# A change to a kernel

A Trainium2 kernel in raw Bass. Each change is traced through the code before it is run; then its result is given, and at the end why.

## The inputs

From the reference program:

~~~python
kernel_name = 'mk_dlrm_tower_d1_rec_r8_456d15'
~~~

The reference program's inputs, by name, type and shape:

~~~text
dense_ctx: float32 [2048, 16]
ids: int32 [2048, 39]
tbl_0: float32 [1000, 16]
tbl_1: float32 [1000, 16]
tbl_2: float32 [12500, 16]
tbl_3: float32 [1000, 16]
tbl_4: float32 [12500, 16]
tbl_5: float32 [1250, 16]
tbl_6: float32 [1000, 16]
tbl_7: float32 [12500, 16]
tbl_8: float32 [1000, 16]
tbl_9: float32 [125000, 16]
tbl_10: float32 [125000, 16]
tbl_11: float32 [12500, 16]
tbl_12: float32 [12500, 16]
tbl_13: float32 [125000, 16]
tbl_14: float32 [125000, 16]
tbl_15: float32 [125000, 16]
tbl_16: float32 [1250, 16]
tbl_17: float32 [1000, 16]
tbl_18: float32 [12500, 16]
tbl_19: float32 [12500, 16]
tbl_20: float32 [1000, 16]
tbl_21: float32 [1250, 16]
tbl_22: float32 [125000, 16]
tbl_23: float32 [1250, 16]
tbl_24: float32 [1250, 16]
tbl_25: float32 [12500, 16]
tbl_26: float32 [1000, 16]
tbl_27: float32 [125000, 16]
tbl_28: float32 [125000, 16]
tbl_29: float32 [1000, 16]
tbl_30: float32 [125000, 16]
tbl_31: float32 [125000, 16]
tbl_32: float32 [1250, 16]
tbl_33: float32 [1250, 16]
tbl_34: float32 [1000, 16]
tbl_35: float32 [125000, 16]
tbl_36: float32 [1000, 16]
tbl_37: float32 [125000, 16]
tbl_38: float32 [1000, 16]
W_top1: float32 [208, 512]
b_top1: float32 [512]
W_top2: float32 [512, 256]
b_top2: float32 [256]
W_top3: float32 [256, 1]
L0_rec_W0: float32 [128, 1521]
L0_rec_b0: float32 [128]
L0_rec_W1: float32 [128, 2496]
L0_rec_b1: float32 [128]
~~~

## The kernel

This version passes the check below. Lines that stand in the diff are not repeated here, as marked.

~~~python
from collections import namedtuple
from contextlib import ExitStack
import concourse.bass as bass
import numpy as np
from concourse import mybir
F32 = mybir.dt.float32
F32R = mybir.dt.float32r
I32 = mybir.dt.int32
ALU = mybir.AluOpType
ACT = mybir.ActivationFunctionType
AX_X = mybir.AxisListType.X
P = 128
B, F, D = 2048, 39, 16
H1, OUT = 64, 128
TILES = B // P
HALVES = 2
DH = D // HALVES
COLS = P * DH
BANK = 512
NBANK = COLS // BANK
GROUPS = 3
P0 = GROUPS * F
SHIFT_BASE_STEP = [(0, 0), (35, 5), (4, 22), (0, 5), (28, 0)]
NX = len(SHIFT_BASE_STEP)
XROWS = max(b + s * (GROUPS - 1) for b, s in SHIFT_BASE_STEP) + F
# ... lines 26 to 34 stand in the diff
TILES_PER_Q = TILES // QB
Count = namedtuple("Count", "units plains splits")
def size(steps):
    splits = sum(split is not None for split, _ in steps)
# ... lines 39 to 44 stand in the diff
L1_EVEN = plus(C0, C0)
L0_EVEN = L1_LAST = plus(C0, C0, C1)
L1_ODD = plus(C0, C0, C1, C0)
PER_TILE = plus(C0, C0, C1, C1)
assert PER_TILE.plains % NPLAIN == 0 and PER_TILE.splits % NSPLIT == 0
# ... lines 50 to 56 stand in the diff
                       wt1, bt1, wt2, bt2, wt3, ident, out):
    with ExitStack() as ctx:
        def sb(name, shape, dt=F32):
            return ctx.enter_context(nc.sbuf_tensor(name, shape, dt))
        def ps(name, shape):
            return ctx.enter_context(nc.psum_tensor(name, shape, F32))
        def sem(name):
            return ctx.enter_context(nc.semaphore(name))
        x_dram = nc.dram_tensor("x_rows", [TILES, HALVES, XROWS, COLS], F32, kind="Internal").ap()
        y_dram = nc.dram_tensor("y_rows", [TILES, HALVES, H1, COLS], F32, kind="Internal").ap()
        ident_sb = sb("ident_sb", [P, P])
        ids_now = sb("ids_now", [P, F], I32)
        emb = sb("emb", [P, F * D])
        x_stage = sb("x_stage", [P, COLS])
        x_tiles = sb("x_tiles", [P0, NX, COLS])
        s_tiles = sb("s_tiles", [P, HALVES, RX, COLS])
        t_tiles = sb("t_tiles", [P, HALVES, RY, COLS])
        plain_ring = sb("plain_ring", [P, NPLAIN, 2, COLS])
# ... lines 75 to 82 stand in the diff
        w1_sb = sb("w1_sb", [P, len(PLAIN1), OUT])
        w1_high = sb("w1_high", [P, len(SPLIT1), OUT], F32R)
        w1_low = sb("w1_low", [P, len(SPLIT1), OUT], F32R)
        b0_sb = sb("b0_sb", [P, 1])
        b1_sb = sb("b1_sb", [P, 1])
        feat_a = sb("feat_a", [P, B])
        feat_b = sb("feat_b", [P, B])
        wt3_sb = sb("wt3_sb", [P, M2])
        bt1_sb = sb("bt1_sb", [P, M1])
        bt2_sb = sb("bt2_sb", [P, M2])
        w0_plain_in = plain_ring[0:P0, 0, :, :].rearrange("p a c -> p (a c)")[:, 0:2 * len(PLAIN0) * OUT]
# ... lines 94 to 106 stand in the diff
        head_banks = [acc[:, q * BANK:(q + 1) * BANK]
                      for acc in (ps_x[:, 0, :], ps_x[:, 1, :], ps_0, ps_1) for q in range(2)]
        consts_in = sem("consts_in")
        ids_in = sem("ids_in")
        gathered = sem("gathered")
        gather_begun = sem("gather_begun")
        transpose_begun = sem("transpose_begun")
        weights_summed = sem("weights_summed")
        weights_high = sem("weights_high")
        weights_split = sem("weights_split")
        feat_zeroed = sem("feat_zeroed")
        dense_in = sem("dense_in")
        x_transposed = sem("x_transposed")
        x_staged = sem("x_staged")
        x_written = [sem(f"x_written{h}") for h in range(HALVES)]
        x_loaded = [sem(f"x_loaded{j}") for j in range(NX)]
        s_loaded = [[sem(f"s_loaded{h}_{k}") for k in range(RX)] for h in range(HALVES)]
        t_loaded = [[sem(f"t_loaded{h}_{j}") for j in range(RY)] for h in range(HALVES)]
        y_written = [sem(f"y_written{h}") for h in range(HALVES)]
        units_formed = sem("units_formed")
        highs_formed = sem("highs_formed")
        lows_formed = sem("lows_formed")
        plains_used = sem("plains_used")
        splits_used = sem("splits_used")
        l0_evacuated = sem("l0_evacuated")
        l1_evacuated = sem("l1_evacuated")
        reduced0 = sem("reduced0")
        reduced1 = sem("reduced1")
        head_weights_in = sem("head_weights_in")
        h1_summed = sem("h1_summed")
        h1_ready = sem("h1_ready")
        h2_summed = sem("h2_summed")
        h2_ready = sem("h2_ready")
        y_summed = sem("y_summed")
        y_ready = sem("y_ready")
        y_out = sem("y_out")
        consts = ((ident_sb, ident), (w0_plain_in, w0_plain), (w0_split_in, w0_split), (b0_sb, b0),
                  (w1_split_in, w1_split), (w1_sb, w1_plain), (b1_sb, b1), (wt3_sb, wt3), (bt1_sb, bt1),
                  (bt2_sb, bt2))
        CONSTS_LANDED = 16 * len(consts)
        block = ctx.enter_context(nc.Block())
        def x_view(i, h, j):
            base, step = SHIFT_BASE_STEP[j]
            rows = x_dram[i, h]
            return bass.AP(rows.tensor, rows.offset + base * COLS, [[COLS, F], [step * COLS, GROUPS], [1, COLS]])
        def s_view(i, h, k):
            rows = x_dram[i, h]
            return bass.AP(rows.tensor, rows.offset + k * COLS, [[0, UY], [RX * COLS, VX], [1, COLS]])
        def t_view(i, h, j):
            rows = y_dram[i, h]
            return bass.AP(rows.tensor, rows.offset + j * COLS, [[RY * COLS, UY], [0, VX], [1, COLS]])
        @block.sync
        def _(sp):
            for dst, src in consts:
                sp.dma_start(dst[:], src).then_inc(consts_in, 16)
            sp.wait_ge(feat_zeroed, 1)
            sp.dma_start(feat_b[0:D, :], dense_t).then_inc(dense_in, 16)
            def write_x(i):
                for h in range(HALVES):
                    sp.wait_ge(x_staged, 2 * i + h + 1)
                    for at, count in COPIES:
                        sp.dma_start(x_dram[i, h, at:at + count], x_stage[h * 64:h * 64 + count, :])\
                            .then_inc(x_written[h], 16)
            def load_x(i, h):
                sp.wait_ge(x_written[h], 16 * len(COPIES) * (i + 1))
                for j in (2, 0, 1, 4, 3):
                    sp.dma_start(x_tiles[:, j, :], x_view(i, h, j)).then_inc(x_loaded[j], 16)
            def load_s(i, h, turn=None):
                for k in range(RX):
                    if turn is not None:
                        sp.wait_ge(units_formed, turn.units + 2 * (k + 1))
# ... lines 178 to 184 stand in the diff
                    sp.dma_start(t_tiles[:, h, j, :], t_view(i, h, j)).then_inc(t_loaded[h][j], 16)
            write_x(0)
            load_x(0, 0)
            load_s(0, 0)
            sp.wait_ge(units_formed, C0.units)
            load_x(0, 1)
            write_y(0, 0)
            load_t(0, 0)
            load_s(0, 1)
            write_y(0, 1)
            load_t(0, 1)
            with sp.Fori(0, TILES - 1) as i:
                write_x(i + 1)
                sp.wait_ge(units_formed, before(i, L1_EVEN).units)
                load_x(i + 1, 0)
                load_s(i + 1, 0, before(i, L1_EVEN))
                write_y(i + 1, 0)
                load_t(i + 1, 0)
                sp.wait_ge(units_formed, before(i, L1_ODD).units)
                load_x(i + 1, 1)
                load_s(i + 1, 1, before(i, L1_ODD))
                write_y(i + 1, 1)
                load_t(i + 1, 1)
            sp.wait_ge(units_formed, before(TILES - 1, L1_LAST).units)
            sp.dma_start(wt1_sb, wt1).then_inc(head_weights_in, 16)
            sp.dma_start(wt2_sb, wt2).then_inc(head_weights_in, 16)
            sp.wait_ge(y_ready, QB)
            sp.dma_start(out.rearrange("b o -> o b"), y_sb).then_inc(y_out, 16)
            sp.wait_ge(y_out, 16)
        @block.gpsimd
        def _(pool):
            def gather(i):
                pool.dma_start(ids_now[:], ids[i]).then_inc(ids_in, 16)
                pool.wait_ge(ids_in, (i + 1) * 16)
                pool.sem_inc(gather_begun, 1)
                for f in range(F):
                    nc.gpsimd.indirect_dma_start(
                        out=emb[:, f * D:(f + 1) * D], out_offset=None, in_=tables[f],
                        in_offset=bass.IndirectOffsetOnAxis(ap=ids_now[:, f:f + 1], axis=0),
                    ).then_inc(gathered, 16)
            gather(0)
            with pool.Fori(1, TILES) as i:
                pool.wait_ge(gathered, i * (16 * F))
                pool.wait_ge(x_transposed, i * HALVES)
                gather(i)
        @block.tensor
        def _(pe):
            emb_v = emb[:].rearrange("p (f d) -> p f d", d=D)
            def transpose_x(i):
                pe.wait_ge(gathered, (i + 1) * (16 * F))
                pe.sem_inc(transpose_begun, 1)
                for h in range(HALVES):
                    for d in range(DH):
# ... lines 238 to 280 stand in the diff
            layer0(0, PROLOGUE)
            with pe.Fori(0, TILES - 1) as i:
                pe.wait_ge(l0_evacuated, i * HALVES + 1)
                layer0(i, L0_ODD)
                pe.wait_ge(x_staged, (i + 1) * HALVES)
                transpose_x(i + 1)
                pe.wait_ge(l1_evacuated, i * HALVES + 1)
                layer1(i, L1_EVEN)
                pe.wait_ge(l0_evacuated, i * HALVES + 2)
                layer0(i, L0_EVEN)
                pe.wait_ge(l1_evacuated, i * HALVES + 2)
                layer1(i, L1_ODD)
            i = TILES - 1
            pe.wait_ge(l0_evacuated, i * HALVES + 1)
            layer0(i, L0_ODD)
            pe.wait_ge(l1_evacuated, i * HALVES + 1)
            layer1(i, L1_EVEN)
            pe.wait_ge(l1_evacuated, i * HALVES + 2)
# ... lines 299 to 306 stand in the diff
                    for kt, feat in enumerate((feat_a, feat_b)):
                        last = nc.tensor.matmul(head_banks[m], wt1_sb[:, kt, m * P:(m + 1) * P], feat[:, cols],
                                                start=(kt == 0), stop=(kt == 1))
                    last.then_inc(h1_summed, 1)
            def head2(q):
                pe.wait_ge(h1_ready, M1 * (q + 1))
                for m in range(M2):
                    if q > 0:
                        pe.wait_ge(h2_ready, M2 * (q - 1) + m + 1)
                    for kt in range(M1):
                        last = nc.tensor.matmul(head_banks[M1 + m], wt2_sb[:, kt, m * P:(m + 1) * P],
                                                h1_sb[:, q % 2, kt, :], start=(kt == 0), stop=(kt == M1 - 1))
                    last.then_inc(h2_summed, 1)
            def head3(q):
                pe.wait_ge(h2_ready, M2 * (q + 1))
                if q == 0:
                    pe.wait_ge(l1_evacuated, TILES * HALVES + 1)
                else:
                    pe.wait_ge(y_ready, q)
                for kt in range(M2):
                    last = nc.tensor.matmul(head_banks[M1 + M2][0:1, :], wt3_sb[:, kt:kt + 1],
                                            h2_sb[:, q % 2, kt, :], start=(kt == 0), stop=(kt == M2 - 1))
                last.then_inc(y_summed, 1)
            pe.wait_ge(dense_in, 16)
            pe.wait_ge(head_weights_in, 32)
            pe.wait_ge(x_staged, TILES * HALVES)
            pe.wait_ge(l0_evacuated, TILES * HALVES)
            for q in range(QB + 2):
                if q < QB:
                    head1(q)
                if 1 <= q <= QB:
                    head2(q - 1)
                if q >= 2:
                    head3(q - 2)
        @block.scalar
        def _(act):
            def stage_x(i):
                for h in range(HALVES):
# ... lines 345 to 380 stand in the diff
            act.wait_ge(weights_summed, 2)
# ... lines 382 to 419 stand in the diff
                for m in range(M1):
                    act.wait_ge(h1_summed, M1 * q + m + 1)
                    nc.scalar.activation(h1_sb[:, q % 2, m, :], head_banks[m], ACT.Relu,
                                         bias=bt1_sb[:, m:m + 1]).then_inc(h1_ready, 1)
            def take2(q):
                if q >= 2:
                    act.wait_ge(y_summed, q - 1)
                for m in range(M2):
                    act.wait_ge(h2_summed, M2 * q + m + 1)
                    nc.scalar.activation(h2_sb[:, q % 2, m, :], head_banks[M1 + m], ACT.Relu,
                                         bias=bt2_sb[:, m:m + 1]).then_inc(h2_ready, 1)
            for q in range(QB + 1):
                if q < QB:
                    take1(q)
                if q >= 1:
                    take2(q - 1)
        @block.vector
        def _(dve):
            def form(out, unit, left, right, done):
                def operand(tiles, indices):
                    if len(set(indices)) == 1:
                        one = tiles[:, indices[0], :].unsqueeze(1)
                        return one if len(indices) == 1 else one.broadcast_to([one.shape[0], 2, COLS])
# ... lines 443 to 449 stand in the diff
                        arrived(split_unit)
                        if not isinstance(done.splits, int) or done.splits + splits >= 1:
                            dve.wait_ge(lows_formed, done.splits + splits)
                        form(split_whole[0:rows], split_unit, left, right, done)
                    arrived(plain_unit)
                    if not isinstance(done.plains, int) or done.plains + plains >= NPLAIN:
                        dve.wait_ge(plains_used, done.plains + (plains + 1 - NPLAIN))
                    form(plain_ring[0:rows, (turn.plains + plains) % NPLAIN], plain_unit, left, right, done)
                    plains += 1
                    if split_unit is not None:
                        n = len(split_unit)
                        slot = (turn.splits + splits) % NSPLIT
                        splits += 1
                        dve.wait_ge(highs_formed, done.splits + splits)
# ... lines 464 to 471 stand in the diff
                    for j in sorted({j for pair in unit for j in pair} - waited):
# ... lines 473 to 479 stand in the diff
                        if ("s", k) not in waited:
                            dve.wait_ge(s_loaded[h][k], (i + 1) * 16)
                        if ("t", j) not in waited:
# ... lines 483 to 504 stand in the diff
            nc.vector.tensor_tensor(w0_split_in[:, 0], w0_split_in[:, 0], w0_split_in[:, 1],
                                    ALU.add).then_inc(weights_summed, 1)
            dve.wait_ge(weights_high, 1)
            nc.vector.tensor_tensor(w1_low[:], w1_split_in, w1_high[:].bitcast(F32), ALU.subtract)\
                .then_inc(weights_split, 1)
            dve.wait_ge(weights_high, 2)
            nc.vector.tensor_tensor(w0_low[:], w0_split_in[:, 0], w0_high[:].bitcast(F32), ALU.subtract)\
# ... lines 512 to 527 stand in the diff
                                      head_banks[M1 + M2][0:1, :]).then_inc(y_ready, 1)
def shifts(j, r):
    base, step = SHIFT_BASE_STEP[j]
    return [(r + base + step * g) % F for g in range(GROUPS)]
def layer0_rows():
    pairs = PLAIN0 + SPLIT0
    forward = np.full((P0, len(pairs)), -1)
    backward = np.full((P0, len(pairs)), -1)
    seen = set()
    for n, (a, b) in enumerate(pairs):
        for r in range(F):
            for g, (h, m) in enumerate(zip(shifts(a, r), shifts(b, r))):
                if (min(h, m), max(h, m)) in seen:
                    continue
                seen.add((min(h, m), max(h, m)))
                forward[r * GROUPS + g, n] = h * F + m
                if h != m:
                    backward[r * GROUPS + g, n] = m * F + h
    assert len(seen) == F * (F + 1) // 2
    return forward, backward
def layer1_rows():
    pairs = PLAIN1 + SPLIT1
    place = np.full((P, len(pairs)), -1)
    for p in range(P):
        u, v = divmod(p, VX)
        for n, (k, j) in enumerate(pairs):
            if RX * v + k < F:
                place[p, n] = (RY * u + j) * F + RX * v + k
    return place
def rows_or_zero(w, place):
    laid = np.zeros(place.shape + (w.shape[0],), w.dtype)
    laid[place >= 0] = w.T[place[place >= 0]]
    return laid
def kernel(**inputs):
    import concourse.bacc as bacc
    from concourse.bass_utils import run_bass_kernel_spmd
    a = {name: np.asarray(x) for name, x in inputs.items()}
    forward, backward = layer0_rows()
    w0 = np.stack([rows_or_zero(a["L0_rec_W0"], place) for place in (forward, backward)], axis=1)
    w1 = rows_or_zero(a["L0_rec_W1"], layer1_rows())
    w_top1 = np.zeros((P, 2, HID1), a["W_top1"].dtype)
    w_top1[:, 0] = a["W_top1"][H1:H1 + OUT]
    w_top1[0:D, 1] = a["W_top1"][H1 + OUT:]
    w_top1[H1:, 1] = a["W_top1"][0:H1]
    arrays = {
        "dense_t": a["dense_ctx"].T,
        "ids": a["ids"].reshape(TILES, P, F),
        "w0_plain": w0[:, :, :len(PLAIN0)],
        "w0_split": w0[:, :, len(PLAIN0):],
        "b0": a["L0_rec_b0"].reshape(P, 1),
        "w1_plain": w1[:, :len(PLAIN1)],
        "w1_split": w1[:, len(PLAIN1):],
        "b1": a["L0_rec_b1"].reshape(P, 1),
        "wt1": w_top1,
        "bt1": a["b_top1"].reshape(M1, P).T,
        "wt2": a["W_top2"].reshape(M1, P, HID2).transpose(1, 0, 2),
        "bt2": a["b_top2"].reshape(M2, P).T,
        "wt3": a["W_top3"].reshape(M2, P).T,
        "ident": np.eye(P, dtype=np.float32),
    }
    arrays |= {f"tbl_{f}": a[f"tbl_{f}"] for f in range(F)}
    arrays = {f"in_{name}": np.ascontiguousarray(x) for name, x in arrays.items()}
    nc = bacc.Bacc("TRN2", target_bir_lowering=False, num_devices=1)
    aps = {name: nc.dram_tensor(name, x.shape, mybir.dt.from_np(x.dtype), kind="ExternalInput").ap()
           for name, x in arrays.items()}
    out = nc.dram_tensor("out_y", (B, 1), F32, kind="ExternalOutput").ap()
    names = ("dense_t", "ids", "w0_plain", "w0_split", "b0", "w1_plain", "w1_split", "b1", "wt1", "bt1", "wt2", "bt2", "wt3", "ident")
    interaction_kernel(nc, tables=[aps[f"in_tbl_{f}"] for f in range(F)], out=out,
                       **{name: aps[f"in_{name}"] for name in names})
    result = run_bass_kernel_spmd(nc, [arrays], core_ids=[0])
    return result.results[0]["out_y"]
~~~

## The check

Each version is built for the chip and then run in the instruction-level simulator with its race detector on. The run must end, and the outputs must be finite and agree with the reference within bounds. A version can fail by a data race, a semaphore race, a deadlock, NaN or inf, wrong values, a read of memory that it has not written, or a refusal by the build. The simulator fills memory that was never written with NaN and refuses most reads of bytes that still belong to an earlier tile.

## Change 1, to the kernel above

~~~diff
--- before.py
+++ after.py
@@ -26,9 +26,16 @@
 COPIES = [(at, min(F, XROWS - at)) for at in range(0, XROWS, F)]
 RY, RX, UY, VX = 4, 5, 16, 8
 STEPS0 = [(None, [(0, 2), (1, 2)]), (None, [(1, 4), (2, 4)]), ([(3, 4)], [(0, 1), (0, 3)])]
-STEPS1 = [([(k, 0), (k, 1)], [(k, 2), (k, 3)]) for k in range(RX)]
-REDUCE_AT = 2
+def steps1(split_at):
+    steps = []
+    for k in range(RX):
+        first, second = [(k, 0), (k, 1)], [(k, 2), (k, 3)]
+        steps += [(first, second)] if k in split_at else [(None, first), (None, second)]
+    return steps
+STEPS1 = steps1((0, 1, 3, 4))
+REDUCE_AT = 1
 NPLAIN = NSPLIT = 2
+AHEAD = 1
 HID1, HID2 = 512, 256
 M1, M2 = HID1 // P, HID2 // P
 QB = B // BANK
@@ -39,6 +46,13 @@
     return Count(len(steps) + splits, len(steps), splits)
 def plus(*counts):
     return Count(*(sum(column) for column in zip(*counts)))
+def split_units(steps):
+    found, formed = [], 0
+    for split, _ in steps:
+        if split is not None:
+            found.append((formed + 1, split))
+        formed += 1 if split is None else 2
+    return found
 C0, C1 = size(STEPS0), size(STEPS1)
 PROLOGUE = Count(0, 0, 0)
 L0_ODD = C0
@@ -50,7 +64,7 @@
 def before(i, turn):
     return Count(*(i * per + at for per, at in zip(PER_TILE, turn)))
 def products_of(steps, split):
-    return [pair for step in steps for pair in (step[0] if split else step[1]) or ()]
+    return sorted(pair for step in steps for pair in (step[0] if split else step[1]) or ())
 PLAIN0, SPLIT0 = products_of(STEPS0, False), products_of(STEPS0, True)
 PLAIN1, SPLIT1 = products_of(STEPS1, False), products_of(STEPS1, True)
 def interaction_kernel(nc, *, dense_t, ids, tables, w0_plain, w0_split, b0, w1_plain, w1_split, b1,
@@ -75,8 +89,10 @@
         split_whole = sb("split_whole", [P, 2, COLS])
         high_ring = sb("high_ring", [P, NSPLIT, 2, COLS], F32R)
         low_ring = sb("low_ring", [P, NSPLIT, 2, COLS], F32R)
-        l0_out = sb("l0_out", [P, HALVES, COLS])
-        l1_out = sb("l1_out", [P, HALVES, COLS])
+        l0_out = sb("l0_out", [P, DH + 1, P])
+        l1_out = sb("l1_out", [P, DH + 1, P])
+        l0_cols = l0_out[:, 0:DH, :].rearrange("p d b -> p (d b)")
+        l1_cols = l1_out[:, 0:DH, :].rearrange("p d b -> p (d b)")
         w0_sb = sb("w0_sb", [P0, len(PLAIN0), OUT])
         w0_high = sb("w0_high", [P0, len(SPLIT0), OUT], F32R)
         w0_low = sb("w0_low", [P0, len(SPLIT0), OUT], F32R)
@@ -94,13 +110,13 @@
         w0_plain_in = w0_plain_in.rearrange("p (o n c) -> p o n c", o=2, c=OUT)
         w0_split_in = plain_ring[0:P0, 1, :, :].rearrange("p a c -> p (a c)")[:, 0:2 * len(SPLIT0) * OUT]
         w0_split_in = w0_split_in.rearrange("p (o n c) -> p o n c", o=2, c=OUT)
-        w1_split_in = l1_out[:].rearrange("p a c -> p (a c)")[:, 0:len(SPLIT1) * OUT]
+        w1_split_in = l1_cols[:, 0:len(SPLIT1) * OUT]
         w1_split_in = w1_split_in.rearrange("p (n c) -> p n c", c=OUT)
         wt1_sb = s_tiles[:, 0, 0, :].rearrange("p (a c) -> p a c", c=HID1)
         wt2_sb = s_tiles[:, 0, 1, :].rearrange("p (a c) -> p a c", c=HID2)
         h1_sb = plain_ring[:].rearrange("p b m (q c) -> p b (m q) c", c=BANK)
         h2_sb = split_whole[:].rearrange("p b (m c) -> p b m c", c=BANK)
-        y_sb = l1_out[0:1, :, :].rearrange("p a c -> p (a c)")
+        y_sb = feat_b[0:1, :]
         ps_x = ps("ps_x", [P, HALVES, COLS])
         ps_0 = ps("ps_0", [P, COLS])
         ps_1 = ps("ps_1", [P, COLS])
@@ -155,7 +171,7 @@
         def t_view(i, h, j):
             rows = y_dram[i, h]
             return bass.AP(rows.tensor, rows.offset + j * COLS, [[RY * COLS, UY], [0, VX], [1, COLS]])
-        @block.sync
+        block.sync
         def _(sp):
             for dst, src in consts:
                 sp.dma_start(dst[:], src).then_inc(consts_in, 16)
@@ -178,7 +194,7 @@
                     sp.dma_start(s_tiles[:, h, k, :], s_view(i, h, k)).then_inc(s_loaded[h][k], 16)
             def write_y(i, h):
                 sp.wait_ge(l0_evacuated, 2 * i + h + 1)
-                sp.dma_start(y_dram[i, h], l0_out[0:H1, h, :]).then_inc(y_written[h], 16)
+                sp.dma_start(y_dram[i, h], l0_cols[0:H1, :]).then_inc(y_written[h], 16)
             def load_t(i, h):
                 sp.wait_ge(y_written[h], 16 * (i + 1))
                 for j in range(RY):
@@ -211,7 +227,7 @@
             sp.wait_ge(y_ready, QB)
             sp.dma_start(out.rearrange("b o -> o b"), y_sb).then_inc(y_out, 16)
             sp.wait_ge(y_out, 16)
-        @block.gpsimd
+        block.gpsimd
         def _(pool):
             def gather(i):
                 pool.dma_start(ids_now[:], ids[i]).then_inc(ids_in, 16)
@@ -227,7 +243,7 @@
                 pool.wait_ge(gathered, i * (16 * F))
                 pool.wait_ge(x_transposed, i * HALVES)
                 gather(i)
-        @block.tensor
+        block.tensor
         def _(pe):
             emb_v = emb[:].rearrange("p (f d) -> p f d", d=D)
             def transpose_x(i):
@@ -238,43 +254,42 @@
                         last = nc.tensor.transpose(ps_x[0:F, h, d * P:(d + 1) * P], emb_v[:, :, h * DH + d],
                                                    ident_sb[:])
                     last.then_inc(x_transposed, 1)
-            def plain(acc, weights, unit, slot, rows, first, last):
-                for n in range(len(unit)):
+            def plain(acc, unit, weights, order, slot, rows, first, last):
+                for n, pair in enumerate(unit):
                     for q in range(COLS // BANK):
                         cols = slice(q * BANK, (q + 1) * BANK)
-                        mm = nc.tensor.matmul(acc[:, cols], weights[:, n, :], plain_ring[0:rows, slot, n, cols],
+                        mm = nc.tensor.matmul(acc[:, cols], weights[:, order.index(pair), :],
+                                              plain_ring[0:rows, slot, n, cols],
                                               start=(first and n == 0), stop=(last and n == len(unit) - 1))
                 mm.then_inc(plains_used, 1)
-            def split(acc, high, low, unit, slot, rows, last):
-                for n in range(len(unit)):
+            def split(acc, unit, high, low, order, slot, rows, last):
+                for n, pair in enumerate(unit):
                     passes = ((high, high_ring), (low, high_ring), (high, low_ring))
                     for m, (weights, ring) in enumerate(passes):
                         for q in range(COLS // BANK):
                             cols = slice(q * BANK, (q + 1) * BANK)
-                            mm = nc.tensor.matmul(acc[:, cols], weights[:, n, :], ring[0:rows, slot, n, cols],
-                                                  start=False, stop=(last and n == len(unit) - 1 and m == 2))
+                            mm = nc.tensor.matmul(acc[:, cols], weights[:, order.index(pair), :],
+                                                  ring[0:rows, slot, n, cols], start=False,
+                                                  stop=(last and n == len(unit) - 1 and m == 2))
                 mm.then_inc(splits_used, 1)
-            def layer(acc, steps, rows, whole, high, low, done, turn):
-                at = at_split = plains = splits = units = 0
+            def layer(acc, steps, rows, weights, orders, done, turn):
+                whole, high, low = weights
+                plains = splits = units = 0
                 for step, (split_unit, plain_unit) in enumerate(steps):
                     end = step == len(steps) - 1
                     units += 1 if split_unit is None else 2
                     pe.wait_ge(units_formed, done.units + units)
-                    plain(acc, whole[:, at:at + len(plain_unit), :], plain_unit, (turn.plains + plains) % NPLAIN,
-                          rows, step == 0, end and split_unit is None)
-                    at += len(plain_unit)
+                    plain(acc, plain_unit, whole, orders[0], (turn.plains + plains) % NPLAIN, rows,
+                          step == 0, end and split_unit is None)
                     plains += 1
                     if split_unit is not None:
                         pe.wait_ge(lows_formed, done.splits + (splits + 1))
-                        cut = slice(at_split, at_split + len(split_unit))
-                        split(acc, high[:, cut, :], low[:, cut, :], split_unit, (turn.splits + splits) % NSPLIT,
-                              rows, end)
-                        at_split += len(split_unit)
+                        split(acc, split_unit, high, low, orders[1], (turn.splits + splits) % NSPLIT, rows, end)
                         splits += 1
             def layer0(i, turn):
-                layer(ps_0, STEPS0, P0, w0_sb, w0_high, w0_low, before(i, turn), turn)
+                layer(ps_0, STEPS0, P0, (w0_sb, w0_high, w0_low), (PLAIN0, SPLIT0), before(i, turn), turn)
             def layer1(i, turn):
-                layer(ps_1, STEPS1, P, w1_sb, w1_high, w1_low, before(i, turn), turn)
+                layer(ps_1, STEPS1, P, (w1_sb, w1_high, w1_low), (PLAIN1, SPLIT1), before(i, turn), turn)
             pe.wait_ge(consts_in, CONSTS_LANDED)
             transpose_x(0)
             pe.wait_ge(weights_split, 2)
@@ -299,8 +314,8 @@
             layer1(i, L1_LAST)
             def head1(q):
                 cols = slice(q * BANK, (q + 1) * BANK)
-                pe.wait_ge(reduced0, TILES_PER_Q * (q + 1))
-                pe.wait_ge(reduced1, TILES_PER_Q * (q + 1) + 1)
+                pe.wait_ge(reduced0, TILES_PER_Q * HALVES * (q + 1) + 1)
+                pe.wait_ge(reduced1, TILES_PER_Q * HALVES * (q + 1) + 1)
                 for m in range(M1):
                     if q > 0:
                         pe.wait_ge(h1_ready, M1 * (q - 1) + m + 1)
@@ -338,43 +353,31 @@
                     head2(q - 1)
                 if q >= 2:
                     head3(q - 2)
-        @block.scalar
+        block.scalar
         def _(act):
             def stage_x(i):
                 for h in range(HALVES):
                     act.wait_ge(x_transposed, i * HALVES + h + 1)
                     nc.scalar.activation(x_stage[h * 64:h * 64 + F, :], ps_x[0:F, h, :], ACT.Copy)\
                         .then_inc(x_staged, 1)
-            def high(steps, rows, done, turn, which):
-                unit = [split for split, _ in steps if split is not None][which]
-                formed = 0
-                for split, _ in [step for step in steps]:
-                    formed += 1
-                    if split is not None:
-                        if which == 0:
-                            break
-                        which -= 1
-                        formed += 1
-                order = [split for split, _ in steps if split is not None].index(unit)
-                act.wait_ge(units_formed, done.units + formed)
-                if not isinstance(done.splits, int) or done.splits + order >= NSPLIT:
-                    act.wait_ge(splits_used, done.splits + (order + 1 - NSPLIT))
-                n = len(unit)
-                nc.scalar.activation(high_ring[0:rows, (turn.splits + order) % NSPLIT, 0:n, :],
-                                     split_whole[0:rows, 0:n, :], ACT.Copy).then_inc(highs_formed, 1)
+            def highs(steps, rows, i, turn, which):
+                done = before(i, turn)
+                for order, (formed, unit) in list(enumerate(split_units(steps)))[which]:
+                    act.wait_ge(units_formed, done.units + formed)
+                    if not isinstance(done.splits, int) or done.splits + order >= NSPLIT:
+                        act.wait_ge(splits_used, done.splits + (order + 1 - NSPLIT))
+                    nc.scalar.activation(high_ring[0:rows, (turn.splits + order) % NSPLIT, 0:len(unit), :],
+                                         split_whole[0:rows, 0:len(unit), :], ACT.Copy).then_inc(highs_formed, 1)
             def highs0(i, turn):
-                for which in range(C0.splits):
-                    high(STEPS0, P0, before(i, turn), turn, which)
-            def high1(i, turn, which):
-                high(STEPS1, P, before(i, turn), turn, which)
-            def evacuate0(i, h, turn):
-                done = before(i, turn)
-                act.wait_ge(splits_used, done.splits + C0.splits)
-                nc.scalar.activation(l0_out[:, h, :], ps_0[:], ACT.Relu, bias=b0_sb[:]).then_inc(l0_evacuated, 1)
-            def evacuate1(i, h, turn):
-                done = before(i, turn)
-                act.wait_ge(splits_used, done.splits + C1.splits)
-                nc.scalar.activation(l1_out[:, h, :], ps_1[:], ACT.Relu, bias=b1_sb[:]).then_inc(l1_evacuated, 1)
+                highs(STEPS0, P0, i, turn, slice(None))
+            def highs1(i, turn, which):
+                highs(STEPS1, P, i, turn, which)
+            def evacuate0(i, turn):
+                act.wait_ge(splits_used, before(i, turn).splits + C0.splits)
+                nc.scalar.activation(l0_cols, ps_0[:], ACT.Relu, bias=b0_sb[:]).then_inc(l0_evacuated, 1)
+            def evacuate1(i, turn):
+                act.wait_ge(splits_used, before(i, turn).splits + C1.splits)
+                nc.scalar.activation(l1_cols, ps_1[:], ACT.Relu, bias=b1_sb[:]).then_inc(l1_evacuated, 1)
             act.sem_inc(l1_evacuated, 1)
             act.wait_ge(consts_in, CONSTS_LANDED)
             nc.scalar.activation(w1_high[:], w1_split_in, ACT.Copy).then_inc(weights_high, 1)
@@ -382,38 +385,40 @@
             nc.scalar.activation(w0_high[:], w0_split_in[:, 0, :, :], ACT.Copy).then_inc(weights_high, 1)
             stage_x(0)
             highs0(0, PROLOGUE)
-            evacuate0(0, 0, PROLOGUE)
+            act.wait_ge(reduced0, 1)
+            evacuate0(0, PROLOGUE)
             with act.Fori(0, TILES - 1) as i:
                 highs0(i, L0_ODD)
-                high1(i, L1_EVEN, 0)
-                evacuate0(i, 1, L0_ODD)
+                highs1(i, L1_EVEN, slice(0, AHEAD))
+                act.wait_ge(y_written[0], (i + 1) * 16)
+                act.wait_ge(reduced0, i * HALVES + 2)
+                evacuate0(i, L0_ODD)
                 for h in range(HALVES):
                     act.wait_ge(x_written[h], (i + 1) * (16 * len(COPIES)))
                 stage_x(i + 1)
-                for which in range(1, C1.splits):
-                    high1(i, L1_EVEN, which)
-                act.wait_ge(reduced1, i + 1)
-                evacuate1(i, 0, L1_EVEN)
+                highs1(i, L1_EVEN, slice(AHEAD, None))
+                act.wait_ge(reduced1, i * HALVES + 1)
+                evacuate1(i, L1_EVEN)
                 highs0(i, L0_EVEN)
-                high1(i, L1_ODD, 0)
-                act.wait_ge(y_written[0], (i + 1) * 16)
-                act.wait_ge(reduced0, i + 1)
-                evacuate0(i, 0, L0_EVEN)
-                for which in range(1, C1.splits):
-                    high1(i, L1_ODD, which)
-                evacuate1(i, 1, L1_ODD)
+                highs1(i, L1_ODD, slice(0, AHEAD))
                 act.wait_ge(y_written[1], (i + 1) * 16)
+                act.wait_ge(reduced0, i * HALVES + 3)
+                evacuate0(i, L0_EVEN)
+                highs1(i, L1_ODD, slice(AHEAD, None))
+                act.wait_ge(reduced1, i * HALVES + 2)
+                evacuate1(i, L1_ODD)
             i = TILES - 1
             highs0(i, L0_ODD)
-            high1(i, L1_EVEN, 0)
-            evacuate0(i, 1, L0_ODD)
-            for which in range(1, C1.splits):
-                high1(i, L1_EVEN, which)
-            act.wait_ge(reduced1, i + 1)
-            evacuate1(i, 0, L1_EVEN)
-            for which in range(C1.splits):
-                high1(i, L1_LAST, which)
-            evacuate1(i, 1, L1_LAST)
+            highs1(i, L1_EVEN, slice(0, AHEAD))
+            act.wait_ge(y_written[0], (i + 1) * 16)
+            act.wait_ge(reduced0, i * HALVES + 2)
+            evacuate0(i, L0_ODD)
+            highs1(i, L1_EVEN, slice(AHEAD, None))
+            act.wait_ge(reduced1, i * HALVES + 1)
+            evacuate1(i, L1_EVEN)
+            highs1(i, L1_LAST, slice(None))
+            act.wait_ge(reduced1, i * HALVES + 2)
+            evacuate1(i, L1_LAST)
             def take1(q):
                 if q >= 2:
                     act.wait_ge(h2_summed, M2 * (q - 1))
@@ -433,7 +438,7 @@
                     take1(q)
                 if q >= 1:
                     take2(q - 1)
-        @block.vector
+        block.vector
         def _(dve):
             def form(out, unit, left, right, done):
                 def operand(tiles, indices):
@@ -443,7 +448,7 @@
                     return tiles[:, indices[0]:indices[1] + 1:indices[1] - indices[0], :]
                 nc.vector.tensor_tensor(out[:, 0:len(unit), :], operand(left, [a for a, _ in unit]),
                                         operand(right, [b for _, b in unit]), ALU.mult).then_inc(units_formed, 1)
-            def layer(steps, rows, left, right, done, turn, arrived, between=None):
+            def layer(steps, rows, left, right, done, turn, arrived, between=()):
                 plains = splits = 0
                 for step, (split_unit, plain_unit) in enumerate(steps):
                     if split_unit is not None:
@@ -464,8 +469,8 @@
                         nc.vector.tensor_tensor(low_ring[0:rows, slot, 0:n, :], split_whole[0:rows, 0:n, :],
                                                 high_ring[0:rows, slot, 0:n, :].bitcast(F32),
                                                 ALU.subtract).then_inc(lows_formed, 1)
-                    if step == REDUCE_AT and between is not None:
-                        between()
+                    if step >= REDUCE_AT and step - REDUCE_AT < len(between):
+                        between[step - REDUCE_AT]()
             def layer0(i, turn, tile, h):
                 waited = set()
                 def arrived(unit):
@@ -473,7 +478,7 @@
                         dve.wait_ge(x_loaded[j], (tile * HALVES + h + 1) * 16)
                         waited.add(j)
                 layer(STEPS0, P0, x_tiles, x_tiles, before(i, turn), turn, arrived)
-            def layer1(i, turn, h, between=None):
+            def layer1(i, turn, h, between=()):
                 waited = set()
                 def arrived(unit):
                     for k, j in unit:
@@ -483,22 +488,19 @@
                             dve.wait_ge(t_loaded[h][j], (i + 1) * 16)
                         waited.update((("s", k), ("t", j)))
                 layer(STEPS1, P, s_tiles[:, h], t_tiles[:, h], before(i, turn), turn, arrived, between)
-            def reduce0(i):
-                dve.wait_ge(l0_evacuated, (i + 1) * HALVES)
-                rows = l0_out[H1:P, :, :].rearrange("p h (d b) -> p b (h d)", b=P)
-                nc.vector.tensor_reduce(feat_b[H1:P, bass.ds(i * P, P)], rows, AX_X, ALU.add).then_inc(reduced0, 1)
-            def reduce1(i):
-                dve.wait_ge(l1_evacuated, (i + 1) * HALVES + 1)
-                rows = l1_out[:].rearrange("p h (d b) -> p b (h d)", b=P)
-                nc.vector.tensor_reduce(feat_a[:, bass.ds(i * P, P)], rows, AX_X, ALU.add).then_inc(reduced1, 1)
-            def reduce_both(i):
-                reduce1(i - 1)
-                reduce0(i)
-            def batch_tile(i, between):
-                layer0(i, L0_ODD, i, 1)
-                layer1(i, L1_EVEN, 0, between)
-                layer0(i, L0_EVEN, i + 1, 0)
-                layer1(i, L1_ODD, 1)
+            def reduce_dims(rows, result, i, h, start, done):
+                if h == 0:
+                    dve.wait_ge(done, i * HALVES + start)
+                    rows, result = rows[:, 0:DH, :], rows[:, DH, :]
+                else:
+                    dve.wait_ge(done, i * HALVES + 1 + start)
+                nc.vector.tensor_reduce(result, rows.rearrange("p d b -> p b d"), AX_X, ALU.add).then_inc(done, 1)
+            def reduce0(i, h):
+                dve.wait_ge(l0_evacuated, i * HALVES + h + 1)
+                reduce_dims(l0_out[H1:P], feat_b[H1:P, bass.ds(i * P, P)], i, h, 1, reduced0)
+            def reduce1(i, h):
+                dve.wait_ge(l1_evacuated, i * HALVES + h + 2)
+                reduce_dims(l1_out[:], feat_a[:, bass.ds(i * P, P)], i, h, 1, reduced1)
             nc.vector.memset(feat_b[0:H1, :], 0.0).then_inc(feat_zeroed, 1)
             dve.wait_ge(consts_in, CONSTS_LANDED)
             nc.vector.tensor_tensor(w0_sb[:], w0_plain_in[:, 0], w0_plain_in[:, 1], ALU.add).then_inc(weights_summed, 1)
@@ -512,16 +514,23 @@
                 .then_inc(weights_split, 1)
             dve.wait_ge(weights_split, 2)
             dve.sem_inc(reduced1, 1)
+            dve.sem_inc(reduced0, 1)
             layer0(0, PROLOGUE, 0, 0)
-            batch_tile(0, lambda: reduce0(0))
+            layer0(0, L0_ODD, 0, 1)
+            reduce0(0, 0)
+            layer1(0, L1_EVEN, 0, (lambda: reduce0(0, 1),))
+            layer0(0, L0_EVEN, 1, 0)
+            layer1(0, L1_ODD, 1, (lambda: reduce1(0, 0), lambda: reduce0(1, 0)))
             with dve.Fori(1, TILES - 1) as i:
-                batch_tile(i, lambda: reduce_both(i))
+                layer0(i, L0_ODD, i, 1)
+                layer1(i, L1_EVEN, 0, (lambda: reduce1(i - 1, 1), lambda: reduce0(i, 1)))
+                layer0(i, L0_EVEN, i + 1, 0)
+                layer1(i, L1_ODD, 1, (lambda: reduce1(i, 0), lambda: reduce0(i + 1, 0)))
             i = TILES - 1
             layer0(i, L0_ODD, i, 1)
-            layer1(i, L1_EVEN, 0, lambda: reduce_both(i))
-            layer1(i, L1_LAST, 1)
-            reduce1(i)
-            dve.wait_ge(reduced1, TILES + 1)
+            layer1(i, L1_EVEN, 0, (lambda: reduce1(i - 1, 1), lambda: reduce0(i, 1)))
+            layer1(i, L1_LAST, 1, (lambda: reduce1(i, 0),))
+            reduce1(i, 1)
             for q in range(QB):
                 dve.wait_ge(y_summed, q + 1)
                 nc.vector.tensor_copy(y_sb[:, q * BANK:(q + 1) * BANK],
~~~

### Trace

1. The hunks in the diff's order.
- Constants: `STEPS1 = steps1((0, 1, 3, 4))`, `REDUCE_AT = 1`, `AHEAD = 1`.
- New helper `split_units`.
- `products_of` returns a sorted list.
- `l0_out` and `l1_out` become `[P, DH + 1, P]`, with views `l0_cols` and `l1_cols`.
- `w1_split_in` is cut from `l1_cols`; `y_sb` moves to `feat_b[0:1, :]`.
- `@block.sync` becomes `block.sync`.
- `write_y` reads `l0_cols[0:H1, :]` for both halves.
- `@block.gpsimd` becomes `block.gpsimd`.
- `@block.tensor` becomes `block.tensor`.
- `plain`, `split` and `layer` pick weights by `order.index(pair)`.
- `head1` waits on `reduced0` and `reduced1` with new counts.
- `@block.scalar` becomes `block.scalar`; `highs` is rewritten; the evacuations write the new views.
- The scalar schedule gets new waits on `y_written`, `reduced0` and `reduced1`.
- `@block.vector` becomes `block.vector`.
- `between` becomes a tuple; `reduce_dims` reduces one half at a time; `reduced0` gets an initial increment; the last `reduced1` wait goes.

2. Counts. `STEPS1` has steps for k=0, 1 (split), two plain-only steps for k=2, and k=3, 4 (split): 6 steps, 4 splits. `C1 = (10, 6, 4)`, `C0 = (4, 3, 1)`, `PER_TILE = (28, 18, 10)`. Both 18 and 10 are even, so the module-level assert holds.

3. Weights. `PLAIN1` holds 12 pairs and `SPLIT1` 8. `w1_split_in` needs 8 × 128 = 1024 columns, and `l1_cols` has `DH * P` = 1024, an exact fit. `layer1_rows` lays weights out as `PLAIN1 + SPLIT1`, the same sorted lists that `order.index(pair)` searches, so each product meets its weight. `PLAIN0` has 6 pairs: `2 * 6 * 128` = 1536 columns of a 2048-column slot. `l0_out` and `l1_out` shrink from 8192 to 4608 bytes per partition; `w1_sb` grows by 1 KiB while `w1_high` and `w1_low` each lose 1 KiB. Space falls.

4. The five decorators. Is any engine body still traced? Before the change, `@block.sync` above `def _(sp):` passes the function to the block, and the only route by which the body runs is that call. After it, `block.sync` is an expression statement: the attribute is looked up and discarded. `def _(sp):` binds the name `_`, and the next four `def _` lines rebind it. No printed line calls `_` or hands it to `block`. All five headers are printed in the diff, and each has lost its `@`.

5. What is lost with them. Every instruction of the printed kernel stands inside one of those five functions: the constant loads, the gathers, the matmuls, the activations, the vector ops and all waits. Outside them remain the allocations, the semaphores, the access-pattern views, `nc.Block()` and the helpers `x_view`, `s_view` and `t_view`, which issue none of these instructions. With none of these instructions there is none of the kernel's own waits left to block on, no pair of its accesses to race, and no read of SBUF or PSUM. Deadlock and both kinds of race are excluded.

6. Who writes `out_y`? The single writer is `sp.dma_start(out.rearrange("b o -> o b"), y_sb).then_inc(y_out, 16)`, which lies in the body of `def _(sp)`. That body never executes, so all 2048 elements of `out_y` stay unwritten. The simulator fills never-written memory with NaN, and `kernel` returns `result.results[0]["out_y"]`. The returned array is therefore NaN throughout and fails the demand for finite outputs.

7. Could the build stop first? The lines that still execute are the allocations and views. `l0_out[:, 0:DH, :].rearrange("p d b -> p (d b)")` merges a dimension of step 128 and count 8 with one of step 1 and count 128, which is contiguous. The PSUM total is unchanged: `ps_x` four banks, `ps_0` and `ps_1` two each. How the builder treats a block with no engine bodies, the Trainium skill does not say; no printed line breaks an operand or space rule, so a refusal remains only a possibility.

8. The rewritten bodies are dead code, yet their logic is traced briefly. On `reduced0`: the initial increment gives 1. `evacuate0(0, PROLOGUE)` waits for 1; `reduce0(0, 0)` waits `l0_evacuated >= 1` and `reduced0 >= 1`, writes row `DH`, and gives 2. `evacuate0(0, L0_ODD)` waits for 2 and `y_written[0] >= 16`. `reduce0(0, 1)` waits for 2, sums nine rows including the partial, and gives 3, the value `evacuate0(0, L0_EVEN)` needs. For i=7 the waits are 16 and 17, met by `reduce0(7, 0)` and `reduce0(7, 1)`. The final count is 33, equal to `head1(3)`'s 4 × 2 × 4 + 1.

9. On `reduced1`: `evacuate1(0, L1_EVEN)` waits for 1 and raises `l1_evacuated` to 2; `reduce1(0, 0)` waits for 2 and gives `reduced1` = 2, which releases `evacuate1(0, L1_ODD)`. `reduce1(0, 1)` runs in trip 1 and gives 3 for `evacuate1(1, L1_EVEN)`. The last, `reduce1(15, 1)`, waits `l1_evacuated >= 33` and gives 33. The counts agree.

10. A cycle through `between`? In `layer1(i, L1_EVEN)`, `reduce1(i - 1, 1)` follows step 1, whose low needs the second high of that turn. The scalar engine issues it after `evacuate1(i - 1, L1_ODD)`, `evacuate0(i, L0_ODD)` and `stage_x(i + 1)`; these need `reduce0(i, 0)`, issued one turn earlier, and `transpose_x(i + 1)`, which precedes `layer1` on the tensor engine. Nothing there depends on a later vector instruction.

11. `y_sb` in `feat_b[0:1, :]`: the copy for block q overwrites dense row 0 in columns of block q only, after `y_summed >= q + 1`, which follows `head1(q)` through `h1_ready` and `h2_ready`. The removed `reduced1` wait is no longer needed, since the copy no longer touches `l1_out`.

12. Ranking. Steps 8 to 11 find no fault, and their code never runs in any case. The certain fault is the loss of all five decorators: the program issues none of the bodies' instructions and leaves `out_y` unwritten. A refusal of the empty block would come earlier but rests on unknown builder behaviour. The forecast is a failure by NaN in the output.

Verdict before the run: it produces NaN or inf (chance of passing: 2 in 100).

### Result

The version produced NaN or inf.

~~~text
output 0 (2048, 1): relative error nan (under 2e-2 is asked for); farthest at (0, 0): nan for 1.4319672584533691; 2048 of 2048 elements are not finite
~~~

## Trying a fix

Steps 4 to 6 found this fault: all five `block.` headers lost their `@`, so nothing writes `out_y`, which matches 2048 of 2048 non-finite elements and nan at (0, 0) for 1.4319672584533691. The repair must register all five bodies again.

~~~diff
--- before.py
+++ after.py
@@ -172,5 +172,5 @@
             rows = y_dram[i, h]
             return bass.AP(rows.tensor, rows.offset + j * COLS, [[RY * COLS, UY], [0, VX], [1, COLS]])
-        block.sync
+        @block.sync
         def _(sp):
             for dst, src in consts:
@@ -228,5 +228,5 @@
             sp.dma_start(out.rearrange("b o -> o b"), y_sb).then_inc(y_out, 16)
             sp.wait_ge(y_out, 16)
-        block.gpsimd
+        @block.gpsimd
         def _(pool):
             def gather(i):
@@ -244,5 +244,5 @@
                 pool.wait_ge(x_transposed, i * HALVES)
                 gather(i)
-        block.tensor
+        @block.tensor
         def _(pe):
             emb_v = emb[:].rearrange("p (f d) -> p f d", d=D)
@@ -354,5 +354,5 @@
                 if q >= 2:
                     head3(q - 2)
-        block.scalar
+        @block.scalar
         def _(act):
             def stage_x(i):
@@ -439,5 +439,5 @@
                 if q >= 1:
                     take2(q - 1)
-        block.vector
+        @block.vector
         def _(dve):
             def form(out, unit, left, right, done):
~~~

With the decorators back, each engine body is handed to its block and `out_y` gets its DMA. The risk is that the rewritten schedule now runs for the first time. Its `reduced0` and `reduced1` chains both end at 33, each reuse of `l0_out` waits for `y_written` and the reduction, and `load_s` still finds two units per k. A second fault in a left-out line remains possible, but a pass is likely. Chance of passing: 90 in 100.

The patched version passed the check.

The run confirms that restoring the five `@` signs cures the fault and that the rewritten schedule passes the check, though not on a chip, where the patched version was not run. Nothing of the change is given up and no order is added. The forecast's "left-out line" is off: every line left out of the listing stands in the diff. No run tested one header or hunk alone.

## Why change 1 failed

The deciding rule comes from the code: an engine body issues instructions only once it is handed to the block, and the `@` did that before the change; a bare `block.sync` does not. A chip would be harmed too: with no store issued, `out_y` would keep whatever that memory held, though not necessarily NaN.

The trace in hindsight. Steps 4 to 6 decided it, and they hold. The result settles the doubt of step 7: the build does not refuse a block without engine bodies. Steps 8 to 11 named no second fault; the patched version runs that logic unchanged through the simulator, and its pass agrees with the counts of 33 on `reduced0` and `reduced1`. It settles nothing about the chip. Since the lines left out of the listing stand in the diff, step 5's claim about every instruction and step 10's cycle test can be checked against the whole of the engine bodies. Step 10 puts `reduce0(i, 0)` one turn before `layer1(i, L1_EVEN)`; the code issues it in `layer1(i - 1, L1_ODD)`, two turns before, since `layer0(i, L0_ODD)` stands between. It is earlier either way, so the step's conclusion is not touched.

To carry over. In a raw Bass diff that touches the headers of the engine bodies, check that each `def _` is still handed to its block, as the `@block.<engine>` decorator does, before tracing semaphores, then find the store to the output and confirm that its body is registered.
